# A change to a kernel

A Trainium2 kernel in raw Bass. Each change is traced through the code before it is run; then its result is given, and at the end why.

## The inputs

From the reference program:

~~~python
kernel_name = 'mk_audio_tower_d1_tok_audfeat512_r4_8bbcc0'
~~~

The reference program's inputs, by name, type and shape:

~~~text
x: float32 [8, 750, 128]
L0_tok_WQ: float32 [3, 128, 128]
L0_tok_WK: float32 [3, 128, 128]
L0_tok_WV: float32 [3, 128, 128]
L0_tok_BQ: float32 [128]
L0_tok_BK: float32 [128]
L0_tok_BV: float32 [128]
L0_attn_expand: float32 [128, 544]
L0_attn_project: float32 [256, 128]
L0_attn_position_bias_mult: float32 []
L0_ffn_router_w: float32 [64, 128]
L0_ffn_w1: float32 [512, 128]
L0_ffn_b1: float32 [512]
L0_ffn_w2: float32 [128, 512]
L0_ffn_b2: float32 [128]
~~~

## The kernel

This version passes the check below. Parts that the changes do not touch are left out, as marked.

~~~python
from contextlib import ExitStack
import concourse.bass as bass
from concourse import mybir
F32 = mybir.dt.float32
BF16 = mybir.dt.bfloat16
U32 = mybir.dt.uint32
ALU = mybir.AluOpType
ACT = mybir.ActivationFunctionType
AX = mybir.AxisListType
P = 128
B, LX = 8, 750
TAPS = 3
L = LX - TAPS + 1
NT = -(-L // P)
LP = NT * P
REST = L - (NT - 1) * P
HALF = L // 2
NH, DH = 8, 16
GH = 4
NG = NH // GH
KS = 6 * DH
KM = KS + 2
STEPS = NG * 2 * NT
LAG = 9
RING = 12
CONVS = 6
AHEAD = 6
TERMS = 6
QUARTERS = 2 * NG
QT = NT // 2
QL = QT * P
QW = (QL, L - QL)
Q_PART = (0, 0, 0, 1, 1, 2)
K_PART = (0, 1, 2, 0, 1, 0)
def rows(t):
    return P if t < NT - 1 else REST
def plain_wait(eng, sem, value):
    eng.wait_ge(sem, value)
def token_attention(nc, ctx, hall, ahead, x, wq, wk, wv, bq, bk, bv):
    def sb(name, shape, dt):
        return ctx.enter_context(nc.sbuf_tensor(name, shape, dt))
    def psum(name, shape, dt):
        return ctx.enter_context(nc.psum_tensor(name, shape, dt))
    def sem(name):
        return ctx.enter_context(nc.semaphore(name))
    w_sb = {n: sb("w_" + n, [P, TAPS, P], F32) for n in "qkv"}
    b_col = {n: sb("b_" + n, [P, 1], F32) for n in "qk"}
    bv_row = sb("bv_row", [P, P], F32)
    ident = sb("ident", [P, P], F32)
    ident_bf = sb("ident_bf", [P, P], BF16)
    warm = sb("warm", [P, 1], F32)
    warm_in = sb("warm_in", [P, 512], BF16)
    xT = sb("xT", [P, 2, LX + 2], F32)
    qk_z = sb("qk_z", [P, 2, L], F32)
    qk_e = sb("qk_e", [P, 2, L], F32)
    parts = {n: sb("parts_" + n, [P, 3, LP], BF16) for n in "qk"}
    q_rep = sb("q_rep", [KM, 2, 2, NH, QL], BF16)
    k_rep = sb("k_rep", [KM, 2, NH, LP], BF16)
    v_z = sb("v_z", [P, NT * P], F32)
    v_e = sb("v_e", [P, NT * P], F32)
    v_hat = sb("v_hat", [P, 2, NT * NH, 32], F32)
    probs = sb("probs", [P, RING, QL], F32)
    out_T = sb("out_T", [P, NG, LP], F32)
    inv_sum = sb("inv_sum", [P, 2, 4 * GH], F32)
    neg_max = sb("neg_max", [P, NH * NT], F32)
    max_parts = sb("max_parts", [P, P], BF16)
    max_T = sb("max_T", [2 * GH * QT, P], BF16)
    ps_max = psum("ps_max", [P, 2, 2, 512], F32)
    ps_st = psum("ps_st", [P, 2, 512], F32)
    ps_pv = psum("ps_pv", [P, 512], F32)
    ps_misc = psum("ps_misc", [P, 512], F32)
    warm_set = sem("a_warm_set")
    loaded = {n: sem("a_loaded_" + n) for n in "qkv"}
    ident_steps = sem("a_ident_steps")
    ident_set = sem("a_ident_set")
    ones_set = sem("a_ones_set")
    v_padded = sem("a_v_padded")
    padded = sem("a_padded")
    x_loaded = [sem(f"a_x_loaded{u}") for u in range(2)]
    p_exp = sem("p_exp")
    p_neg = sem("p_neg")
    p_hi = sem("p_hi")
    p_res = sem("p_res")
    p_mid = sem("p_mid")
    p_split = sem("p_split")
    conv_full = sem("a_conv_full")
    z_copied = sem("a_z_copied")
    z_exped = sem("a_z_exped")
    z_negd = sem("a_z_negd")
    qk_elu = sem("a_qk_elu")
    part_1 = sem("a_part_1")
    qk_resid = sem("a_qk_resid")
# ... lines 93 to 105 left out
    p_ready = sem("c_p_ready")
    pv_done = sem("c_pv_done")
    pv_copied = sem("c_pv_copied")
    o_turned = sem("c_o_turned")
# ... lines 110 to 112 left out
    PADDED = 6
    def passed(n, which):
        return 4 * n - 2 + ("q", "k", "v0", "v1").index(which) + 1
    def bank_of(n, i):
        if n == 0:
            return ps_max[:, i // 2, i % 2, :] if i < 4 else (ps_st[:, 0, :], ps_pv)[i - 4]
        return ps_st[:, 1, :] if (n, i) == (1, 1) else ps_misc
    REP = TERMS * 16
    def replicate_q(eng, n, u, t):
        eng.dma_start(q_rep[DH * t:DH * (t + 1), n % 2, u, :, :],
                      parts["q"][:, Q_PART[t], QL * u:QL * (u + 1)]).then_inc(q_rep_done[u], 16)
    def replicate_k(eng, n, g, t):
        eng.dma_start(k_rep[DH * t:DH * (t + 1), n % 2, GH * g:GH * (g + 1), :],
                      parts["k"][GH * DH * g:GH * DH * (g + 1), K_PART[t], :]).then_inc(k_rep_done[g], 16)
    def probs_step(it, s):
        cb, cs = (it, s - LAG) if s >= LAG else (it - 1, s + STEPS - LAG)
        return (cb, cs) if 0 <= cb < B else None
    def turns(it):
        return (13, 14, 16, 17) if it < B else (1, 2, LAG + 2, LAG + 3)
    def pair_slot(n):
        return (ps_max[:, 0, :, :], ps_max[:, 1, :, :], ps_st[:, :, :])[n // 2 % 3]
    @block.sync
    def _(sp):
        def load_x(n):
            sp.dma_start(xT[:, n % 2, 0:LX], x[n, :, :]).then_inc(x_loaded[n % 2], 16)
        def load_w(n, w):
            sp.dma_start(w_sb[n][:, :, :], w).then_inc(loaded[n], 16)
        load_w("q", wq)
        load_x(0)
        sp.dma_start(b_col["q"][:, :], bq.rearrange("(c o) -> c o", o=1)).then_inc(loaded["q"], 16)
        load_w("k", wk)
        sp.dma_start(b_col["k"][:, :], bk.rearrange("(c o) -> c o", o=1)).then_inc(loaded["k"], 16)
        load_w("v", wv)
        sp.dma_start(bv_row[:, :], bass.AP(tensor=bv.tensor, offset=0, ap=[[0, P], [1, P]])).then_inc(loaded["v"], 16)
        load_x(1)
        sp.wait_ge(padded, PADDED)
        for t, j in sorted(enumerate(Q_PART), key=lambda tj: tj[1]):
            sp.wait_ge((p_hi, p_mid, p_split)[j], 2)
            replicate_q(sp, 0, 0, t)
        for t in range(TERMS):
            replicate_q(sp, 0, 1, t)
        sp.wait_ge(p_split, 4)
        for t in range(TERMS):
            replicate_k(sp, 0, 1, t)
        def replicate_all_q(n):
            sp.wait_ge(qk_split, 2 * (n - 1) + 1)
            for u in range(2):
                if n > 1:
                    sp.wait_ge(p_ready, (n - 2) * 96 + 72 + 24 * u)
                for t in range(TERMS):
                    replicate_q(sp, n, u, t)
        def replicate_all_k(n):
            sp.wait_ge(qk_split, 2 * (n - 1) + 2)
            for g in range(NG):
                for t in range(TERMS):
                    replicate_k(sp, n, g, t)
        def maxima_rows(mb, k):
            g, u = k // 2, k % 2
            sp.wait_ge(mx_copied, mb * QUARTERS + k + 1)
            sp.dma_start(q_rep[KS:KM, mb % 2, u, GH * g:GH * g + GH, :], max_T[:, :]).then_inc(mx_rows, 16)
        for it in range(B):
            n = it + 1
            if it > 0:
                maxima_rows(it - 1, 3)
            maxima_rows(it, 0)
            if n < B:
                replicate_all_q(n)
            maxima_rows(it, 1)
            if n + 1 < B:
                sp.wait_ge(conv_full, CONVS * it + CONVS)
                load_x(n + 1)
            if n < B:
                replicate_all_k(n)
            maxima_rows(it, 2)
            if it == B - 1:
                ahead["load"](sp)
        maxima_rows(B - 1, 3)
    @block.gpsimd
    def _(pool):
        pool.memset(ident[:, :], 0.0).then_inc(ident_steps, 1)
        pool.wait_ge(ident_steps, 1)
        pool.affine_select(out=ident[:, :], in_=ident[:, :], compare_op=ALU.not_equal, fill=1.0, base=0,
                           pattern=[[-1, P]], channel_multiplier=1).then_inc(ident_steps, 1)
        pool.wait_ge(ident_steps, 2)
        pool.tensor_copy(ident_bf[:, :], ident[:, :]).then_inc(ident_set, 1)
        pool.wait_ge(ident_set, 1)
        pool.memset(k_rep[KS:KM, :, :, :], 1.0).then_inc(ones_set, 1)
        pool.wait_ge(ones_set, 1)
        ahead["start_scales"](pool)
        def negative(n, which):
            t = {"q": qk_e[:, 0, :], "k": qk_e[:, 1, :], "v0": v_e[:, 0:4 * P], "v1": v_e[:, 4 * P:NT * P]}[which]
            pool.wait_ge(z_exped, passed(n, which))
            pool.tensor_scalar(t, t, 1.0, -1.0, ALU.min, ALU.add).then_inc(z_negd, 1)
        def residue(n, w):
            i = "qk".index(w)
            pool.wait_ge(part_1, 2 * (n - 1) + i + 1)
            pool.tensor_tensor(qk_e[:, i, :], qk_z[:, i, :], parts[w][:, 0, 0:L], ALU.subtract).then_inc(qk_resid, 1)
        def third_part(n, w):
            i = "qk".index(w)
            pool.wait_ge(part_2, 2 * (n - 1) + i + 1)
            pool.tensor_tensor(parts[w][:, 2, 0:L], qk_e[:, i, :], parts[w][:, 1, 0:L], ALU.subtract).then_inc(qk_split, 1)
        negative(0, "v0")
        negative(0, "v1")
        for it in range(B):
            n = it + 1
            if n < B:
                for w in "qk":
                    negative(n, w)
                    residue(n, w)
                    third_part(n, w)
                negative(n, "v0")
                negative(n, "v1")
            if it == B - 1:
                ahead["constants"](pool)
            if it > 0:
                ahead["scales"](pool, it - 1, plain_wait)
        ahead["second_norm"](pool, 0, plain_wait)
        ahead["residual"](pool, 0)
    @block.scalar
    def _(act):
        act.wait_ge(ident_set, 1)
        act.activation(warm[:, :], ident[:, 0:1], ACT.Exp)
        def first_exp(i):
            w, cols = i // 2, slice(HALF * (i % 2), HALF * (i % 2) + HALF)
            if i % 2 == 0:
                act.wait_ge(loaded["qk"[w]], 32)
            act.wait_ge(conv_full, i + 1)
            act.activation(qk_e[:, w, cols], bank_of(0, i)[:, 0:HALF], ACT.Exp, bias=b_col["qk"[w]][:, 0:1]).then_inc(p_exp, 1)
        def first_high(i):
            w, cols = i // 2, slice(HALF * (i % 2), HALF * (i % 2) + HALF)
            act.wait_ge(z_copied, i + 1)
            act.copy(parts["qk"[w]][:, 0, cols], qk_z[:, w, cols]).then_inc(p_hi, 1)
        def first_middle(i):
            w, cols = i // 2, slice(HALF * (i % 2), HALF * (i % 2) + HALF)
            act.wait_ge(p_res, i + 1)
            act.copy(parts["qk"[w]][:, 1, cols], qk_e[:, w, cols]).then_inc(p_mid, 1)
        def exp_qk(n, w):
            i = "qk".index(w)
            act.wait_ge(z_copied, CONVS * n + 2 * i + 2)
            if n > 1:
                act.wait_ge(qk_split, 2 * (n - 2) + i + 1)
            else:
                act.wait_ge(p_split, 2 * i + 2)
            act.activation(qk_e[:, i, :], qk_z[:, i, :], ACT.Exp).then_inc(z_exped, 1)
        def exp_v(n, r):
            t = slice(4 * r * P, (4, NT)[r] * P)
            act.wait_ge(z_copied, CONVS * n + 5 + r)
            if n > 0:
                act.wait_ge(v_ready, 2 * (n - 1) + r + 1)
            act.activation(v_e[:, t], v_z[:, t], ACT.Exp).then_inc(z_exped, 1)
        def high_part(n, w):
            i = "qk".index(w)
            act.wait_ge(qk_elu, 2 * (n - 1) + i + 1)
            for done in (q_rep_done if w == "q" else k_rep_done):
                act.wait_ge(done, REP * n)
            act.copy(parts[w][:, 0, 0:L], qk_z[:, i, :]).then_inc(part_1, 1)
        def middle_part(n, w):
            i = "qk".index(w)
            act.wait_ge(qk_resid, 2 * (n - 1) + i + 1)
            act.copy(parts[w][:, 1, 0:L], qk_e[:, i, :]).then_inc(part_2, 1)
        def maxima_turned(mb, k):
            m = mb * QUARTERS + k
            act.wait_ge(mx_turned, m + 1)
            if m > 0:
                act.wait_ge(mx_rows, 16 * m)
            act.copy(max_T[:, :], ps_misc[0:2 * GH * QT, 0:P // 2].bitcast(BF16)).then_inc(mx_copied, 1)
        def copy_output(cb, i):
            act.wait_ge(pv_done, cb * STEPS + NT * i + NT)
            u = i % 2
            act.copy(out_T[:, i // 2, QL * u:QL * u + QW[u]], ps_pv[:, 0:QW[u]]).then_inc(pv_copied, 1)
        def between(it, s):
            n = it + 1
            if s == 0 and it > 0:
                maxima_turned(it - 1, 3)
            if s in (6, 12, 18) and it < B:
                maxima_turned(it, s // 6 - 1)
            for cb in (it - 1, it):
                i = (s + (it - cb) * STEPS - LAG - 2 - (NT - 1)) / NT
                if 0 <= cb < B and i in range(4):
                    copy_output(cb, int(i))
            if n < B:
                if s == 6:
                    middle_part(n, "q")
                if s == 11:
                    exp_v(n, 0)
                if s == 13:
                    exp_v(n, 1)
        def after(it, s):
            n = it + 1
            if it == B and s == 2:
                ahead["bias_exp"](act, 0)
            if n < B:
                if s == 0:
                    exp_qk(n, "q")
                if s == 4:
                    high_part(n, "q")
                if s == 6:
                    exp_qk(n, "k")
                if s == 10:
                    high_part(n, "k")
                if s == 11:
                    middle_part(n, "k")
        first_exp(0)
        first_high(0)
        for i in range(1, 4):
            first_exp(i)
            first_middle(i - 1)
            first_high(i)
        first_middle(3)
        act.wait_ge(padded, PADDED)
        for t, j in sorted(enumerate(K_PART), key=lambda tj: tj[1]):
            act.wait_ge((p_hi, p_mid, p_split)[j], 4)
            replicate_k(act, 0, 0, t)
        exp_v(0, 0)
        exp_v(0, 1)
        for it in range(B + 1):
            for s in range(STEPS):
                c = probs_step(it, s)
                for j in range(GH):
                    if c and (it < B or j % 2 == 0):
                        cb, cs = c
                        n, kt, w = GH * cs + j, cs % NT, QW[cs // NT % 2]
                        act.wait_ge(st_full, cb * 96 + n + (2 if it == B else 1))
                        if j == 0 and (cb > 0 or cs >= 3):
                            act.wait_ge(pv_done, cb * STEPS + cs - 2)
                        if it == B:
                            act.activation(probs[0:rows(kt), n % RING:n % RING + 2, 0:w], pair_slot(n)[0:rows(kt), :, 0:w],
                                           ACT.Exp, scale=DH ** -0.5).then_inc(p_ready, 2)
                        else:
                            act.activation(probs[0:rows(kt), n % RING, 0:w], ps_st[0:rows(kt), n % 2, 0:w], ACT.Exp,
                                           scale=DH ** -0.5).then_inc(p_ready, 1)
                    if j == 1:
                        between(it, s)
                after(it, s)
    @block.vector
    def _(dve):
        dve.memset(warm_in[:, :], 0.0625).then_inc(warm_set, 1)
        for n in "qk":
            dve.memset(parts[n][:, :, L:LP], 0.0).then_inc(padded, 1)
        dve.memset(out_T[:, :, L:LP], 1.0).then_inc(padded, 1)
        dve.memset(neg_max[:, :], 0.0).then_inc(padded, 1)
        dve.memset(max_parts[:, :], 0.0).then_inc(padded, 1)
        dve.memset(v_hat[:, :, :, DH:32], 0.0).then_inc(padded, 1)
        dve.wait_ge(padded, PADDED)
        dve.memset(v_hat[:, :, :, DH:DH + 1], 1.0).then_inc(v_padded, 1)
        def first_elu(i):
            w, cols = i // 2, slice(HALF * (i % 2), HALF * (i % 2) + HALF)
            dve.wait_ge(p_exp, i + 1)
            dve.tensor_scalar(qk_e[:, w, cols], qk_e[:, w, cols], 1.0, -1.0, ALU.min, ALU.add).then_inc(p_neg, 1)
            dve.wait_ge(p_neg, i + 1)
            dve.scalar_tensor_tensor(qk_z[:, w, cols], bank_of(0, i)[:, 0:HALF], b_col["qk"[w]][:, 0:1], qk_e[:, w, cols],
                                     ALU.add, ALU.max).then_inc(z_copied, 1)
        def first_residue(i):
            w, cols = i // 2, slice(HALF * (i % 2), HALF * (i % 2) + HALF)
            dve.wait_ge(p_hi, i + 1)
            dve.tensor_tensor(qk_e[:, w, cols], qk_z[:, w, cols], parts["qk"[w]][:, 0, cols], ALU.subtract).then_inc(p_res, 1)
        def first_third(i):
            w, cols = i // 2, slice(HALF * (i % 2), HALF * (i % 2) + HALF)
            dve.wait_ge(p_mid, i + 1)
            dve.tensor_tensor(parts["qk"[w]][:, 2, cols], qk_e[:, w, cols], parts["qk"[w]][:, 1, cols], ALU.subtract).then_inc(p_split, 1)
        def copy_qk(n, i):
            w, cols = i // 2, slice(HALF * (i % 2), HALF * (i % 2) + HALF)
            dve.wait_ge(conv_full, CONVS * n + i + 1)
            if i % 2 == 0 and n > 1:
                dve.wait_ge(qk_resid, 2 * (n - 2) + w + 1)
            dve.tensor_scalar(qk_z[:, w, cols], bank_of(n, i)[:, 0:HALF], b_col["qk"[w]][:, 0:1], None, ALU.add).then_inc(z_copied, 1)
        def copy_v(n, r):
            t, nt = slice(4 * r * P, (4, NT)[r] * P), (4, 2)[r]
            if n == 0 and r == 0:
                dve.wait_ge(loaded["v"], 32)
            dve.wait_ge(conv_full, CONVS * n + 5 + r)
            dve.tensor_tensor(v_z[:, t].rearrange("p (n d) -> p n d", d=P),
                              bank_of(n, 4 + r)[:, 0:nt * P].rearrange("p (n d) -> p n d", d=P),
                              bv_row[:, :].unsqueeze(1).broadcast_to([P, nt, P]), ALU.add).then_inc(z_copied, 1)
        def elu_qk(n, w):
            i = "qk".index(w)
            dve.wait_ge(z_negd, passed(n, w))
            dve.tensor_tensor(qk_z[:, i, :], qk_z[:, i, :], qk_e[:, i, :], ALU.max).then_inc(qk_elu, 1)
        def elu_v(n, r):
            t, nt = slice(4 * r * P, (4, NT)[r] * P), (4, 2)[r]
            dve.wait_ge(z_negd, passed(n, f"v{r}"))
            if n > 1:
                dve.wait_ge(pv_done, (n - 1) * STEPS)
            dve.tensor_tensor(v_hat[:, n % 2, 4 * r * NH:(4 * r + nt) * NH, 0:DH],
                              v_z[:, t].rearrange("p (n d) -> p n d", d=DH),
                              v_e[:, t].rearrange("p (n d) -> p n d", d=DH), ALU.max).then_inc(v_ready, 1)
        def outputs(cb, g, r):
            nt, k = (4, 2)[r], cb * 4 + 2 * g + r + 1
            dve.wait_ge(o_turned, k)
            o = ps_misc[:, 0:nt * P].rearrange("p (n d) -> p n d", d=32)
            dve.reciprocal(inv_sum[:, r, 0:nt * GH], o[:, :, DH]).then_inc(o_inv, 1)
            dve.wait_ge(o_inv, k)
            h = hall[:, cb * LP + 4 * r * P:cb * LP + (4 * r + nt) * P].rearrange("p (t c) -> p t c", c=P)
            dve.tensor_tensor(h[:, :, GH * DH * g:GH * DH * (g + 1)].rearrange("p t (n d) -> p t n d", d=DH),
                              o[:, :, 0:DH].rearrange("p (t n) d -> p t n d", t=nt),
                              inv_sum[:, r, 0:nt * GH].rearrange("p (t n) -> p t n", t=nt).unsqueeze(3).broadcast_to([P, nt, GH, DH]),
                              ALU.mult).then_inc(o_done, 1)
        def maxima(mb, k):
            m, w = mb * QUARTERS + k, GH * QT
            dve.wait_ge(sc_max, mb * 48 + 12 * k + 12)
            if m > 0:
                dve.wait_ge(mx_turned, m)
            dve.tensor_copy(max_parts[:, 0:w], neg_max[:, w * k:w * k + w]).then_inc(mx_hi, 1)
            dve.wait_ge(mx_hi, m + 1)
            dve.tensor_tensor(max_parts[:, w:2 * w], neg_max[:, w * k:w * k + w], max_parts[:, 0:w], ALU.subtract).then_inc(mx_split, 1)
        def row_max(it, n):
            g, t, j = n // 24, n % 24 // GH, n % GH
            col = ((2 * g + t // QT) * GH + j) * QT + t % QT
            dve.wait_ge(sc_full, it * 48 + n + 1)
            dve.tensor_reduce(neg_max[0:rows(t), col:col + 1], ps_max[0:rows(t), n % 2, :, 0:HALF],
                              AX.XY, ALU.max, negate=True).then_inc(sc_max, 1)
        def before(it, s):
            n = it + 1
            if n < B:
                if s == 0:
                    copy_qk(n, 1)
                if s in (3, 6):
                    copy_qk(n, 2 + (s - 3) // 3)
                if s in (10, 12):
                    copy_v(n, (s - 10) // 2)
            if s == 21 and n + 1 < B:
                copy_qk(n + 1, 0)
            if s == 0 and it > 0:
                maxima(it - 1, 3)
            if s in (6, 12, 18) and it < B:
                maxima(it, s // 6 - 1)
            if it == B and s == 2:
                ahead["repeat_weights"](dve)
                ahead["normalise"](dve, 0)
                ahead["bias_sigmoid"](dve)
            if it > 0 and s - 1 in turns(it):
                k = turns(it).index(s - 1)
                outputs(it - 1, k // 2, k % 2)
        def between(it, s):
            n = it + 1
            if n < B:
                if s == 3:
                    elu_qk(n, "q")
                if s == 9:
                    elu_qk(n, "k")
                if s in (18, 23):
                    elu_v(n, (s - 18) // 5)
            if 0 < it < B and s in (19, 20, 21, 22):
                if s == 19:
                    dve.wait_ge(o_done, it * 4)
                ahead["statistics"](dve, it - 1, plain_wait, s - 19)
        first_elu(0)
        first_residue(0)
        for i in range(1, 4):
            first_elu(i)
            first_third(i - 1)
            first_residue(i)
        first_third(3)
        copy_v(0, 0)
        copy_v(0, 1)
        copy_qk(1, 0)
        elu_v(0, 0)
        elu_v(0, 1)
        for it in range(B + 1):
            for s in range(STEPS):
                before(it, s)
                if it < B:
                    row_max(it, 2 * s)
                between(it, s)
                if it < B:
                    row_max(it, 2 * s + 1)
    @block.tensor
    def _(pe):
        held = []
        def take(reader, value):
            if held:
                pe.wait_ge(*held.pop())
            held.append((reader, value))
            return ps_misc
        def scores_T(it, cb, cs, j):
            g, qh, kt = cs // 12, cs % 12 // NT, cs % NT
            n, h = GH * cs + j, GH * g + j
            out = ps_st[:, n % 2, :]
            if it == B:
                out = pair_slot(n)[:, j % 2, :]
                if j % 2 == 0 and n < GH * (STEPS - LAG) + 4:
                    pe.wait_ge(sc_max, it * 48)
                elif j % 2 == 0:
                    pe.wait_ge(p_ready, cb * 96 + n - 4)
            elif cb > 0 or n >= 2:
                pe.wait_ge(p_ready, cb * 96 + n - 1)
            else:
                pe.wait_ge(z_copied, CONVS - 1 + 3 * n)
            if cb == 0 and n == 0:
                pe.wait_ge(ones_set, 1)
                pe.wait_ge(v_padded, 1)
            if kt == 0 and j == 0:
                pe.wait_ge(mx_rows, 16 * (cb * QUARTERS + cs // NT + 1))
            pe.matmul(out[0:rows(kt), 0:QW[qh]], k_rep[0:KM, cb % 2, h, kt * P:kt * P + rows(kt)],
                      q_rep[0:KM, cb % 2, qh, h, 0:QW[qh]], start=True, stop=True).then_inc(st_full, 1)
        def scores(it, n):
            g, t, j = n // 24, n % 24 // GH, n % GH
            h = GH * g + j
            if n >= 2 or it > 0:
                pe.wait_ge(sc_max, it * 48 + n - 1)
            else:
                pe.wait_ge(z_copied, 2 * n + 2)
            if n % 24 == 0:
                pe.wait_ge(k_rep_done[g], REP * (it + 1))
            if n in (0, GH * QT):
                pe.wait_ge(q_rep_done[t // QT], REP * (it + 1))
            for hh in range(2):
                last = pe.matmul(ps_max[0:rows(t), n % 2, hh, 0:HALF], q_rep[0:KS, it % 2, t // QT, h, t % QT * P:t % QT * P + rows(t)],
                                 k_rep[0:KS, it % 2, h, hh * HALF:hh * HALF + HALF], start=True, stop=True)
            last.then_inc(sc_full, 1)
        def apply(cb, cs):
            g, kt, w = cs // 12, cs % NT, QW[cs // NT % 2]
            pe.wait_ge(p_ready, cb * 96 + GH * cs + GH)
            if cs == 0:
                pe.wait_ge(v_ready, cb * 2 + 2)
            if kt == 0 and (cb > 0 or cs > 0):
                pe.wait_ge(pv_copied, cb * 4 + cs // NT)
            elif kt == 0:
                pe.wait_ge(z_copied, CONVS)
            for j in range(GH):
                n = GH * cs + j
                last = pe.matmul(ps_pv[32 * j:32 * j + 32, 0:w], v_hat[0:rows(kt), cb % 2, kt * NH + GH * g + j, :],
                                 probs[0:rows(kt), n % RING, 0:w], start=(kt == 0), stop=(kt == NT - 1), tile_position=(0, 32 * j))
            last.then_inc(pv_done, 1)
        def conv_tap(n, i, tap):
            if tap == 0 and n > 0 and (n, i) != (1, 1):
                take(z_copied, CONVS * n + i + 1)
            if tap == 0 and i == 0:
                pe.wait_ge(x_loaded[n % 2], 16 * (n // 2) + 16)
            if tap == 0 and n == 0 and i % 2 == 0:
                pe.wait_ge(loaded["qk"[i // 2]], 32)
            lo = tap + HALF * (i % 2)
            ins = pe.matmul(bank_of(n, i)[:, 0:HALF], w_sb["qk"[i // 2]][:, tap, :], xT[:, n % 2, lo:lo + HALF],
                            start=(tap == 0), stop=(tap == TAPS - 1))
            if tap == TAPS - 1:
                ins.then_inc(conv_full, 1)
        def conv_v(n, t):
            r = t // 4
            if t == 0 and n == 0:
                pe.wait_ge(loaded["v"], 32)
            if t % 4 == 0 and n > 0:
                take(z_copied, CONVS * n + 5 + r)
            for tap in range(TAPS):
                last = pe.matmul(bank_of(n, 4 + r)[0:rows(t), (t % 4) * P:(t % 4 + 1) * P],
                                 xT[:, n % 2, tap + t * P:tap + t * P + rows(t)],
                                 w_sb["v"][:, tap, :], start=(tap == 0), stop=(tap == TAPS - 1))
            if t in (3, NT - 1):
                last.then_inc(conv_full, 1)
        def turn_outputs(cb, g, r):
            nt = (4, 2)[r]
            bank = take(o_done, cb * 4 + 2 * g + r + 1)
            pe.wait_ge(pv_copied, cb * 4 + 2 * g + 2)
            for t in range(nt):
                last = pe.transpose(bank[:, t * P:(t + 1) * P], out_T[:, g, (4 * r + t) * P:(4 * r + t + 1) * P], ident[:, :])
            last.then_inc(o_turned, 1)
        def turn_maxima(mb, k):
            m = mb * QUARTERS + k
            bank = take(mx_copied, m + 1)
            pe.wait_ge(mx_split, m + 1)
            pe.transpose(bank[:, 0:P // 2].bitcast(BF16), max_parts[:, :], ident_bf[:, :]).then_inc(mx_turned, 1)
        def chunk(it, s):
            n = it + 1
            if n < B:
                if s < 6:
                    conv_tap(n, 2 + s // 3, s % 3)
                elif s < 12:
                    conv_v(n, s - 6)
            if n + 1 < B and s >= STEPS - AHEAD:
                conv_tap(n + 1, (s - 18) // 3, s % 3)
            if it > 0 and s in turns(it):
                k = turns(it).index(s)
                turn_outputs(it - 1, k // 2, k % 2)
        pe.wait_ge(warm_set, 1)
        for _ in range(9):
            pe.matmul(ps_pv[:, :], warm_in[:, 0:P], warm_in[:, :], start=True, stop=True)
        for i in range(4):
            for tap in range(TAPS):
                conv_tap(0, i, tap)
        for t in range(NT):
            conv_v(0, t)
        for i in range(2):
            for tap in range(TAPS):
                conv_tap(1, i, tap)
        pe.wait_ge(ident_set, 1)
        pe.wait_ge(padded, PADDED)
        for it in range(B + 1):
            for s in range(STEPS):
                c = probs_step(it, s)
                if it < B:
                    scores(it, 2 * s)
                if c:
                    scores_T(it, *c, 0)
                    scores_T(it, *c, 1)
                p = s - LAG - 2
                cb, cs = (it, p) if p >= 0 else (it - 1, p + STEPS)
                if 0 <= cb < B:
                    apply(cb, cs)
                if s == 0 and it > 0:
                    turn_maxima(it - 1, 3)
                if s in (6, 12, 18) and it < B:
                    turn_maxima(it, s // 6 - 1)
                if it < B:
                    scores(it, 2 * s + 1)
                if c:
                    scores_T(it, *c, 2)
                    scores_T(it, *c, 3)
                chunk(it, s)
QK = 16
E2 = 256
NE, CAP = 64, 128
FFN = 512
NF = FFN // P
EPS = 1e-5
NEG = -1e30
PLACES = ([("values", 0), ("values", 1), ("local", 0), ("local", 1)] + [("scores", t) for t in range(NT)]
          + [("turn3", 0), ("logits", 0), ("turn_max", 0)]
          + [("ffn1", f) for f in range(NF)] + [("ranks", 0), ("scores_T", 0), ("scores_T", 1), ("scores_T", 2), ("ffn2", 0),
             ("scores_T", 3), ("scores_T", 4), ("scores_T", 5), ("ffn2", 1), ("turn2", 0), ("attend", 0), ("qk", 0),
             ("turn_att", 0), ("qk", 1), ("project", 0)])
SLOT = {place: n % 4 for n, place in enumerate(PLACES)}
def gated_ahead(nc, ctx, hall, expand, project, pos_mult, router_T, w1_T, b1, w2_T, b2):
    def sb(name, shape, dt):
        return ctx.enter_context(nc.sbuf_tensor(name, shape, dt))
    def sem(name):
        return ctx.enter_context(nc.semaphore(name))
    expand_sb = sb("expand_sb", [P, 2 * QK + 2 * E2], F32)
    qk_w = sb("qk_w", [P, 2, 6, QK], F32)
    project_sb = sb("project_sb", [P, 2, P], F32)
    router_sb = sb("router_sb", [P, NE], F32)
    w1_sb = sb("w1_sb", [P, FFN], F32)
    w2_sb = sb("w2_sb", [P, NF, P], F32)
    b1_col = sb("b1_col", [P, NF], F32)
    b2_row = sb("b2_row", [P, P], F32)
    mult_col = sb("mult_col", [P, 1], F32)
    ident = sb("ident2", [P, P], F32)
    ident_bf = sb("ident2_bf", [P, P], BF16)
    mask_q = sb("mask_q", [P, P], BF16)
    mask_k = sb("mask_k", [P, P], BF16)
    before_bf = sb("before_bf", [P, P], BF16)
    ones_bf = sb("ones_bf", [P, P], BF16)
    expert_i = sb("expert_i", [P, NE], mybir.dt.int32)
    expert = sb("expert", [P, NE], F32)
    dist_i = sb("dist_i", [P, L], mybir.dt.int32)
    bias_fac = sb("bias_fac", [P, L], F32)
    take_out = sb("take_out", [KS, 2, 2], F32)
    half_neg = sb("half_neg", [P, NT], F32)
    mv2 = sb("mv2", [P, NT, 2], F32)
    st2 = sb("st2", [P, NT, 6], F32)
    rs = {n: sb("rs_" + n, [P, NT], F32) for n in ("v", "v2", "v3", "z", "znm", "zr", "znmr")}
    rs_all = sb("rs_all", [P, B * 3 * NT], F32)
    nx1 = sb("nx1", [P, NT, P], F32)
    nx2 = sb("nx2", [P, NT, P], F32)
    hn = sb("hn", [P, NT, P], F32)
    loaded = sem("g_loaded")
    made = sem("g_made")
    by_term = sem("g_by_term")
    biased = sem("g_biased")
    N_MADE = 26
    S = {n: sem("g_" + n) for n in ("x_stat", "x_agg", "x_pool", "x_nx1", "x_nx2", "x_hn", "x_turned")}
    def scale(n, which, t=None):
        return rs_all[:, bass.ds((n * 3 + which) * NT + (t or 0), NT if t is None else 1)]
    def load(sp):
        for dst, src in ((expand_sb[:, :], expand), (project_sb[:, :, :], project.rearrange("(a p) n -> p a n", a=2)),
                         (router_sb[:, :], router_T), (w1_sb[:, :], w1_T), (w2_sb[:, :, :], w2_T.rearrange("(f p) n -> p f n", f=NF)),
                         (b1_col[:, :], b1), (b2_row[:, :], bass.AP(tensor=b2.tensor, offset=0, ap=[[0, P], [1, P]])),
                         (mult_col[:, :], bass.AP(tensor=pos_mult.tensor, offset=0, ap=[[0, P], [1, 1]]))):
            sp.dma_start(dst, src).then_inc(loaded, 16)
    def constants(pool):
        count = [0]
        def step(ins):
            count[0] += 1
            ins.then_inc(made, 1)
            pool.wait_ge(made, count[0])
        def select(t, op, fill, base, per_partition, per_column):
            step(pool.affine_select(out=t, in_=t, compare_op=op, fill=fill, base=base,
                                    pattern=[[per_column, t.shape[-1]]], channel_multiplier=per_partition))
# ... lines 689 to 712 left out
    def bias_exp(act, k):
        if k == 0:
            act.wait_ge(made, N_MADE)
        else:
            act.wait_ge(biased, 3)
        act.activation(bias_fac[:, :], bias_fac[:, :], ACT.Exp).then_inc(biased, 1)
    def bias_sigmoid(dve):
        dve.wait_ge(biased, 1)
        dve.tensor_scalar(bias_fac[:, :], bias_fac[:, :], 1.0, None, ALU.add).then_inc(biased, 1)
        dve.wait_ge(biased, 2)
        dve.reciprocal(bias_fac[:, :], bias_fac[:, :]).then_inc(biased, 1)
    def repeat_weights(dve):
        dve.wait_ge(loaded, 16 * 8)
        for j in range(2):
            dve.tensor_copy(qk_w[:, j, :, :], expand_sb[:, QK * j:QK * j + QK].unsqueeze(1).broadcast_to([P, 6, QK])).then_inc(by_term, 1)
    def statistics(dve, n, wait_apart, part=None):
        for t in range(NT):
            if part in (None, t // 2):
                dve.bn_stats(st2[:, t, :], hall[:, bass.ds(n * LP + t * P, P)]).then_inc(S["x_stat"], 1)
        if part in (None, 3):
            wait_apart(dve, S["x_pool"], n * 8 + 8)
            wait_apart(dve, S["x_stat"], n * NT + NT)
            for t in range(NT):
                dve.bn_aggr(mv2[:, t, :], st2[:, t, :]).then_inc(S["x_agg"], 1)
    def start_scales(pool):
        pool.memset(half_neg[:, :], -0.5).then_inc(S["x_pool"], 8)
    def scales(pool, n, wait_apart):
        def step(k, ins):
            ins.then_inc(S["x_pool"], 1)
            wait_apart(pool, S["x_pool"], n * 8 + k + 9)
# ... lines 743 to 752 left out
    def second_norm(pool, n, wait_apart):
        wait_apart(pool, S["x_nx1"], n + 1)
        if not isinstance(n, int) or n > 0:
            wait_apart(pool, S["x_turned"], n)
        pool.tensor_tensor(nx2[:, :, :], nx1[:, :, :], scale(n, 2).unsqueeze(2).broadcast_to([P, NT, P]),
                           ALU.mult).then_inc(S["x_nx2"], 1)
    def normalise(dve, n):
        dve.wait_ge(S["x_pool"], n * 8 + 12)
        if not isinstance(n, int) or n > 0:
            dve.wait_ge(S["x_hn"], n)
        for t in range(NT):
            last = dve.tensor_scalar(nx1[:, t, :], hall[:, bass.ds(n * LP + t * P, P)], scale(n, 0, t),
                                     scale(n, 1, t), ALU.mult, ALU.add)
        last.then_inc(S["x_nx1"], 1)
    def residual(pool, n):
        pool.tensor_tensor(hn[:, :, :], nx1[:, :, :], hall[:, bass.ds(n * LP, LP)].rearrange("p (t c) -> p t c", c=P),
                           ALU.add).then_inc(S["x_hn"], 1)
# ... lines 770 to 779 left out
def gated_units(nc, ctx, G, hall, out):
    def sb(name, shape, dt):
        return ctx.enter_context(nc.sbuf_tensor(name, shape, dt))
    def sem(name):
        return ctx.enter_context(nc.semaphore(name))
# ... lines 785 to 804 left out
    vals = sb("vals", [P, NT, P + 1], F32)
    gel_l = sb("gel_l", [P, HALF], F32)
    localT = sb("localT", [P, LP], F32)
    nmax = sb("nmax", [P, NT], F32)
# ... lines 809 to 841 left out
    slots = ctx.enter_context(nc.psum_tensor("slots", [P, 4, 1024], F32))
    setup = sem("g_setup")
    N_SETUP = 8
    S = {n: sem("g_" + n) for n in (
# ... lines 846 to 853 left out
    def run(eng, body):
        body(-1, (True, False, False))
        body(0, (True, True, False))
        body(1, (True, True, True))
        with eng.Fori(2, B - 1) as r:
            body(r, (True, True, True))
        body(B - 1, (False, True, True))
        body(B, (False, False, True))
    def wait_apart(eng, sem, value):
        if not isinstance(value, int):
            value = eng.to_reg(value)
            eng.wait_ge(loaded, 16 * 8)
        eng.wait_ge(sem, value)
    def first(it, at):
        return isinstance(it, int) and it <= at
    @block.sync
    def _(sp):
        def body(it, stages):
            _, y, z = stages
            if y:
                wait_apart(sp, S["y_maxT"], it + 1)
                for j in range(2):
                    sp.dma_start(qk_rep[KS + j:KS + j + 1, 0, :], nmax_T[j * NT:(j + 1) * NT, :]).then_inc(S["y_rows"], 16)
            if z:
                wait_apart(sp, S["z_out"], it)
                sp.dma_start(out[bass.ds(it - 1, 1), 0:(NT - 1) * P, :].rearrange("b (t p) c -> p (b t) c", p=P),
                             y_out[:, 0:NT - 1, :]).then_inc(S["z_stored"], 16)
                sp.dma_start(out[bass.ds(it - 1, 1), (NT - 1) * P:L, :].rearrange("b p c -> p (b c)"),
                             y_out[0:REST, NT - 1, :]).then_inc(S["z_stored"], 16)
# ... lines 883 to 885 left out
    def _(pool):
        count = [0]
        def step(ins):
            count[0] += 1
            ins.then_inc(setup, 1)
            pool.wait_ge(setup, count[0])
# ... lines 892 to 900 left out
        def chain(sem, per, n, k, ins):
            ins.then_inc(sem, 1)
            wait_apart(pool, sem, n * per + k + 1)
        def body(it, stages):
# ... lines 905 to 916 left out
            if z:
# ... lines 918 to 921 left out
                pool.tensor_tensor(lg_d[:, :, 0:NE], lg[:, :, :], top[:, :, 0:1].broadcast_to([P, NT, NE]),
                                   ALU.subtract).then_inc(S["z_d"], 1)
                pool.tensor_tensor(lg_d[:, :, NE:NE + 1], top[:, :, 1:2], top[:, :, 0:1], ALU.subtract).then_inc(S["z_d"], 1)
            if x and not first(it, -1):
                G["second_norm"](pool, it + 1, wait_apart)
# ... lines 927 to 961 left out
    def _(act):
        act.wait_ge(loaded, 16 * 8)
        def body(it, stages):
            x, y, z = stages
            def local(j):
                act.wait_ge(S["x_loc"], it * 2 + j + 1)
                if j or not first(it, 0):
                    act.wait_ge(S["x_localT"], it * 2 + j)
                act.activation(gel_l[:, :], slots[:, SLOT["local", j], 512:512 + HALF], ACT.Gelu).then_inc(S["x_gel_l"], 1)
            def logits(n):
                act.wait_ge(S["z_d"], n * 2 + 2)
                if not first(it, 1):
                    act.wait_ge(S["z_p2"], n)
                act.activation(lg_e[:, :, :], lg_d[:, :, :], ACT.Exp).then_inc(S["z_e"], 1)
            if y:
                for j, (t0, nt) in enumerate(((0, 4), (4, 2))):
                    act.wait_ge(S["x_val"], it * 2 + j + 1)
                    if j or not first(it, 0):
                        act.wait_ge(S["x_vals"], it * 2 + j)
                    act.activation(gel[:, 0:nt, :], slots[:, SLOT["values", j], 0:nt * E2].rearrange("p (t c) -> p t c", c=E2)[:, :, P:E2],
# ... lines 982 to 997 left out
            if z:
                for f in range(NF):
# ... lines 1000 to 1002 left out
                    act.activation(hid[:, f, 0:L].rearrange("p (a l) -> p a l", a=2),
                                   slots[:, SLOT["ffn1", f], :].rearrange("p (a l) -> p a l", a=2)[:, :, 0:HALF],
                                   ACT.Gelu, bias=b1_col[:, f:f + 1]).then_inc(S["z_hid"], 1)
            if z and not y:
# ... lines 1007 to 1019 left out
            def split(j, second):
                n = it + 1
                if second:
                    act.wait_ge(S["x_left"], n * 2 + j + 1)
                    act.copy(part_b[:, j, :], left_a[:, j, :]).then_inc(S["x_part_b"], 1)
                    return
                act.wait_ge(S["x_qk"], n * 2 + j + 1)
                if not first(it, -1):
                    act.wait_ge(S["x_rep"], n * 2 + j - 1)
                act.copy(part_a[:, j, :].rearrange("p (a l) -> p a l", a=2),
                         slots[0:KS, SLOT["qk", j], :].rearrange("p (a l) -> p a l", a=2)[:, :, 0:HALF]).then_inc(S["x_part_a"], 1)
            if x:
                act.wait_ge(S["x_turned"], it + 2)
# ... lines 1033 to 1041 left out
        def maxima(it):
            act.wait_ge(S["y_turned_max"], it + 1)
            if not first(it, 0):
                act.wait_ge(S["y_rows"], it * 32)
            act.copy(nmax_T[:, :], slots[0:2 * NT, SLOT["turn_max", 0], 0:P // 2].bitcast(BF16)).then_inc(S["y_maxT"], 1)
        run(act, body)
    @block.vector
    def _(dve):
        def split_first(n, j):
            z_ps = slots[0:KS, SLOT["qk", j], :].rearrange("p (a l) -> p a l", a=2)[:, :, 0:HALF]
            dve.wait_ge(S["x_part_a"], n * 2 + j + 1)
            dve.scalar_tensor_tensor(left_a[:, j, :].rearrange("p (a l) -> p a l", a=2), part_a[:, j, :].rearrange("p (a l) -> p a l", a=2),
                                     take_out[:, j, 0:1], z_ps, ALU.mult, ALU.add).then_inc(S["x_left"], 1)
        def split_rest(n, j):
            dve.wait_ge(S["x_part_b"], n * 2 + j + 1)
            dve.scalar_tensor_tensor(qk_rep[0:KS, j, 0:L], part_b[:, j, :], take_out[:, j, 1:2], left_a[:, j, :],
                                     ALU.mult, ALU.add).then_inc(S["x_rep"], 1)
        def body(it, stages):
# ... lines 1060 to 1062 left out
            def maxima(t):
                dve.wait_ge(S["y_sc"], it * NT + t + 1)
                dve.tensor_reduce(nmax[0:rows(t), t:t + 1], slots[0:rows(t), SLOT["scores", t], 0:min(P * (t + 1), L)],
                                  AX.X, ALU.max, negate=True).then_inc(S["y_max"], 1)
            def values(j):
                t0, nt = ((0, 4), (4, 2))[j]
                dve.wait_ge(S["x_gel"], it * 2 + j + 1)
                dve.tensor_tensor(vals[:, t0:t0 + nt, 0:P], slots[:, SLOT["values", j], 0:nt * E2].rearrange("p (t c) -> p t c", c=E2)[:, :, 0:P],
                                  gel[:, 0:nt, :], ALU.mult).then_inc(S["x_vals"], 1)
            def transform(j):
                n, ts = it - 1, slice(3 * j, 3 * j + 3)
                dve.wait_ge(S["z_f2"], n * 2 + j + 1)
                if not first(it, 1):
                    dve.wait_ge(S["z_yg"], n)
                dve.tensor_tensor(y_b[:, ts, :], slots[:, SLOT["ffn2", j], 0:3 * P].rearrange("p (t c) -> p t c", c=P),
                                  b2_row[:, :].unsqueeze(1).broadcast_to([P, 3, P]), ALU.add).then_inc(S["z_yb"], 1)
            def local(j):
                dve.wait_ge(S["x_gel_l"], it * 2 + j + 1)
                dve.tensor_tensor(localT[:, HALF * j:HALF * j + HALF], slots[:, SLOT["local", j], 0:HALF], gel_l[:, :],
                                  ALU.mult).then_inc(S["x_localT"], 1)
            if z:
# ... lines 1084 to 1097 left out
            if y:
# ... lines 1099 to 1110 left out
                dve.wait_ge(S["y_hi"], it + 1)
                dve.tensor_tensor(nmax_parts[:, NT:2 * NT], nmax[:, :], nmax_parts[:, 0:NT], ALU.subtract).then_inc(S["y_split"], 1)
            if first(it, -1):
                G["statistics"](dve, B - 1, wait_apart)
# ... lines 1115 to 1188 left out
    def _(pe):
# ... lines 1190 to 1192 left out
        def body(it, stages):
# ... lines 1194 to 1196 left out
            if not first(it, 0):
                before = [("turn_att", 0, "y_attT", it), ("project", 0, "y_h2", it)]
                if x or y:
                    before += [("qk", j, "x_left", it * 2 + j + 1) for j in range(2)]
                for name, j, reader, value in before:
                    tenants[SLOT[name, j]] = (S[reader], value)
            def take(name, i, reader, value):
                k = SLOT[name, i]
                if k in tenants:
                    pe.wait_ge(*tenants[k])
                tenants[k] = (S[reader], value)
                return slots[:, k, :]
            def pieces(lo, hi):
                return [(a, min(b, hi)) for a, b in ((lo, 512), (512, 1024)) if a < min(b, hi)] if lo < 512 else [(lo, hi)]
            def turn(slot, src):
                for t in range(NT):
                    last = pe.transpose(slot[:, t * P:(t + 1) * P], src[:, t, :], ident[:, :])
                return last
            def ffn1(f):
                n = it - 1
                o = take("ffn1", f, "z_hid", n * NF + f + 1)
                for h in range(2):
                    last = pe.matmul(o[:, 512 * h:512 * h + HALF], w1_sb[:, f * P:(f + 1) * P], nx3T[:, h * HALF:(h + 1) * HALF],
                                     start=True, stop=True)
                last.then_inc(S["z_f1"], 1)
            def ffn2(j):
                n = it - 1
                o = take("ffn2", j, "z_yb", n * 2 + j + 1)
                if j == 0:
                    pe.wait_ge(S["z_hid"], n * NF + NF)
                for t in range(3 * j, 3 * j + 3):
                    for f in range(NF):
                        last = pe.matmul(o[:, (t % 3) * P:(t % 3 + 1) * P], hid[:, f, (t * P):(t + 1) * P], w2_sb[:, f, :],
                                         start=(f == 0), stop=(f == NF - 1))
                last.then_inc(S["z_f2"], 1)
# ... lines 1232 to 1244 left out
            def values(j):
                t0, nt = ((0, 4), (4, 2))[j]
                o = take("values", j, "x_vals", it * 2 + j + 1)
                for t in range(t0, t0 + nt):
                    c = (t - t0) * E2
                    last = pe.matmul(o[:, c:c + E2].rearrange("p (a c) -> p a c", a=2), nx2T[:, t * P:(t + 1) * P],
                                     expand_sb[:, 2 * QK:2 * QK + 2 * E2].rearrange("p (a c) -> p a c", a=2)[:, :, P:E2],
                                     start=True, stop=True)
                last.then_inc(S["x_val"], 1)
            def local(j):
                o = take("local", j, "x_localT", it * 2 + j + 1)
                for a in range(2):
                    c = 2 * QK + a * E2
                    last = pe.matmul(o[:, 512 * a:512 * a + HALF], expand_sb[:, c:c + P], nx2T[:, j * HALF:(j + 1) * HALF],
                                     start=True, stop=True)
                last.then_inc(S["x_loc"], 1)
            def scores_T(k):
                o = take("scores_T", k, "y_raw", it * NT + k + 1)
                if k == 0:
                    pe.wait_ge(S["y_rows"], it * 32 + 32)
                w = L - P * k
                for a, b in pieces(0, w):
                    diag = a == 0
                    last = pe.matmul(o[0:rows(k), a:b], qk_rep[0:KM, 1, k * P:k * P + rows(k)], qk_rep[0:KM, 0, k * P + a:k * P + b],
                                     start=True, stop=not diag)
                    if diag:
                        last = pe.matmul(o[0:rows(k), 0:rows(k)], ident_bf[0:rows(k), 0:rows(k)], mask_k[0:rows(k), 0:rows(k)],
                                         start=False, stop=True)
                last.then_inc(S["y_st"], 1)
            def qk(j):
                n = it + 1
                o = take("qk", j, "x_left", n * 2 + j + 1)
                if j == 0:
                    pe.wait_ge(S["x_nx2T"], n + 1)
                for h in range(2):
                    last = pe.matmul(o[0:KS, 512 * h:512 * h + HALF], qk_w[:, j, :, :].rearrange("p a c -> p (a c)"),
                                     nx2T[:, h * HALF:(h + 1) * HALF], start=True, stop=True)
                last.then_inc(S["x_qk"], 1)
            if y:
# ... lines 1284 to 1343 left out
            if x:
                qk(0)
            if y:
                o = take("turn_att", 0, "y_attT", it + 1)
                pe.wait_ge(S["y_norm"], it + 1)
                turn(o, att).then_inc(S["y_turned"], 1)
            if x:
                qk(1)
            if y:
                o = take("project", 0, "y_h2", it + 1)
# ... lines 1354 to 1361 left out
def build(nc, x, wq, wk, wv, bq, bk, bv, expand, project, pos_mult, router_T, w1_T, b1, w2_T, b2, out):
    with ExitStack() as whole:
        hall = whole.enter_context(nc.sbuf_tensor("hall", [P, B * LP], F32))
        ahead = gated_ahead(nc, whole, hall, expand, project, pos_mult, router_T, w1_T, b1, w2_T, b2)
        with ExitStack() as ctx:
            token_attention(nc, ctx, hall, ahead, x, wq, wk, wv, bq, bk, bv)
        with ExitStack() as ctx:
            gated_units(nc, ctx, ahead, hall, out)
def kernel(**inputs):
# ... lines 1371 to 1373 left out
    def plain(name):
        return np.ascontiguousarray(inputs[name])
# ... lines 1376 to 1393 left out
    args = [nc.dram_tensor(n, a.shape, mybir.dt.from_np(a.dtype), kind="ExternalInput").ap() for n, a in arrays.items()]
    args.append(nc.dram_tensor("out_h", (B, L, P), F32, kind="ExternalOutput").ap())
# ... lines 1396 to 1398 left out
~~~

## The check

Each version is built for the chip and then run in the instruction-level simulator with its race detector on. The run must end, and the outputs must be finite and agree with the reference within bounds. A version can fail by a data race, a semaphore race, a deadlock, NaN or inf, wrong values, a read of memory that it has not written, or a refusal by the build. The simulator fills memory that was never written with NaN and refuses most reads of bytes that still belong to an earlier tile.

## Change 1, to the kernel above

~~~diff
--- before.py
+++ after.py
@@ -22,7 +22,7 @@
 KM = KS + 2
 STEPS = NG * 2 * NT
 LAG = 9
-RING = 12
+RING = 16
 CONVS = 6
 AHEAD = 6
 TERMS = 6
@@ -196,6 +196,13 @@
         pool.wait_ge(ident_steps, 2)
         pool.tensor_copy(ident_bf[:, :], ident[:, :]).then_inc(ident_set, 1)
         pool.wait_ge(ident_set, 1)
+        def first_third(i):
+            w, cols = i // 2, slice(HALF * (i % 2), HALF * (i % 2) + HALF)
+            pool.wait_ge(p_mid, i + 1)
+            pool.tensor_tensor(parts["qk"[w]][:, 2, cols], qk_e[:, w, cols], parts["qk"[w]][:, 1, cols], ALU.subtract).then_inc(p_split, 1)
+        for i in range(4):
+            first_third(i)
+        pool.wait_ge(p_split, 4)
         pool.memset(k_rep[KS:KM, :, :, :], 1.0).then_inc(ones_set, 1)
         pool.wait_ge(ones_set, 1)
         ahead["start_scales"](pool)
@@ -333,8 +340,8 @@
                         cb, cs = c
                         n, kt, w = GH * cs + j, cs % NT, QW[cs // NT % 2]
                         act.wait_ge(st_full, cb * 96 + n + (2 if it == B else 1))
-                        if j == 0 and (cb > 0 or cs >= 3):
-                            act.wait_ge(pv_done, cb * STEPS + cs - 2)
+                        if j == 0 and (cb > 0 or cs >= 4):
+                            act.wait_ge(pv_done, cb * STEPS + cs - 3)
                         if it == B:
                             act.activation(probs[0:rows(kt), n % RING:n % RING + 2, 0:w], pair_slot(n)[0:rows(kt), :, 0:w],
                                            ACT.Exp, scale=DH ** -0.5).then_inc(p_ready, 2)
@@ -366,10 +373,6 @@
             w, cols = i // 2, slice(HALF * (i % 2), HALF * (i % 2) + HALF)
             dve.wait_ge(p_hi, i + 1)
             dve.tensor_tensor(qk_e[:, w, cols], qk_z[:, w, cols], parts["qk"[w]][:, 0, cols], ALU.subtract).then_inc(p_res, 1)
-        def first_third(i):
-            w, cols = i // 2, slice(HALF * (i % 2), HALF * (i % 2) + HALF)
-            dve.wait_ge(p_mid, i + 1)
-            dve.tensor_tensor(parts["qk"[w]][:, 2, cols], qk_e[:, w, cols], parts["qk"[w]][:, 1, cols], ALU.subtract).then_inc(p_split, 1)
         def copy_qk(n, i):
             w, cols = i // 2, slice(HALF * (i % 2), HALF * (i % 2) + HALF)
             dve.wait_ge(conv_full, CONVS * n + i + 1)
@@ -460,9 +463,7 @@
         first_residue(0)
         for i in range(1, 4):
             first_elu(i)
-            first_third(i - 1)
             first_residue(i)
-        first_third(3)
         copy_v(0, 0)
         copy_v(0, 1)
         copy_qk(1, 0)
@@ -605,7 +606,8 @@
                     scores_T(it, *c, 1)
                 p = s - LAG - 2
                 cb, cs = (it, p) if p >= 0 else (it - 1, p + STEPS)
-                if 0 <= cb < B:
+                if 0 <= cb < B and cs % 2 == 1:
+                    apply(cb, cs - 1)
                     apply(cb, cs)
                 if s == 0 and it > 0:
                     turn_maxima(it - 1, 3)
~~~

### Trace

1. Hunks in order.
   - `RING` goes from 12 to 16. This alters the shape of `probs` and every `n % RING`.
   - On gpsimd, `first_third(0..3)` is added between the wait on `ident_set` and the memset of `k_rep[KS:KM]`, followed by `pool.wait_ge(p_split, 4)`. It reads `qk_e` and `parts[..][:, 1]`, writes `parts[..][:, 2]`, waits on `p_mid` and increments `p_split`.
   - On scalar, the guard before an exp becomes `cs >= 4` with `pv_done >= cb * STEPS + cs - 3`.
   - On vector, `first_third` and its four calls disappear, and the `p_mid` waits go with them.
   - On tensor, `apply` runs in pairs `cs - 1, cs` when `cs` is odd. This touches `ps_pv`, `pv_done`, and the waits on `p_ready`, `v_ready`, `pv_copied` and `z_copied`.

2. Space. `probs` grows from 12·384·4 = 18432 to 16·384·4 = 24576 bytes a partition. The large residents of the first phase are `q_rep` 24576, `k_rep` 24576, `probs` 24576, `v_hat` 12288, `parts` 9216, `out_T` 6144, `xT` 6016, `qk_z` and `qk_e` 11968, `v_z` and `v_e` 6144, `w_sb` 4608, and about 3150 in small tensors. That is about 133260. `hall` adds 24576, and the printed tensors of `gated_ahead` add about 27330. The total is near 185170, against about 208 KiB = 212992 usable by the Trainium skill's SBUF page. Some lines of `gated_ahead` are left out. The printed part leaves more than 27000 bytes, and the growth is 6144.

3. Ring slots. Step `cs` fills n = 4cs..4cs+3, so its slots were last held by step cs-4. For cb = 0, cs = 3 the slots are 12..15, which are fresh, so no wait is due. For cs = 4 the slots are 0..3 and the wait is `pv_done >= 1`, meaning step 0 is applied. A middle trip, cb = 3, cs = 0, waits for 72 - 3 = 69, which covers global step 68 = 72 - 4. Its slots are 0..3. Step 20 of cb = 2 has n = 80, and 80 % 16 = 0, so the slots match across the batch border because 96 % 16 = 0. The last trip, cb = 7, cs = 23, waits for 188, covering global step 187 = 191 - 4. The new guard exactly matches the depth of 16.

4. Paired exps at it = B write `n % RING:n % RING + 2` with n even, so at most slots 14:16. The slice stays in bounds. The j = 2 write needs no wait of its own, since `pv_done` is incremented by the last of four matmuls of a step, and the skill's TensorE page says matmuls complete in program order.

5. Does the pairing drop or repeat a step? In PE iteration s, cs = s - 11, or s + 13 for the previous batch. It is odd when s is even. For it = 0: s = 11 gives cs 0 and nothing; s = 12 applies 0 and 1; s = 22 applies 10 and 11. For it = 1: s = 0 applies 12 and 13 of batch 0; s = 10 applies 22 and 23; s = 12 starts batch 1. For it = B: s = 10 applies 22 and 23 of batch 7, and later cb = B is refused. Since 24 is even, no pair spans a batch. Order and count are the old ones.

6. Can the delay of an even step lock PE and ACT? ACT exponentiates step cs in iteration cs + 9 and needs steps up to cs - 4 applied. If cs - 4 is odd, PE applied it in iteration cs + 7; if even, in cs + 8. Both precede cs + 9. In the other direction, PE in iteration s needs `p_ready` through step s - 11, which ACT finishes in iteration s - 2. That work itself needs applies through s - 15. `scores_T` j = 0 in iteration s waits for exps already issued. Each dependence points backward, so this loop has no cycle.

7. `copy_output(cb, i)` waits for 6i + 6 steps and runs in ACT iteration 6i + 16, which is even. There PE applies cs = 6i + 5, after `scores_T` j = 0 and 1, which is what ACT consumes before `between`. The timing is unchanged. Next, `apply` with kt = 0 has cs = 6i + 6, issued first in the pair of iteration 6i + 18, and waits for `pv_copied` of cb·4 + i + 1. So could the second of a pair overwrite an output not yet copied? kt = 0 always falls on an even cs, and its own wait precedes both.

8. Other readers of `pv_done`: `elu_v(n, r)` waits for (n-1)·24, reached in PE iteration (n-1, 10), while DVE asks at s = 18. `turn_outputs` at it = B uses iterations 1, 2, 11 and 12. The first two need copies i = 0 and 1 from the preceding `it`, and the last two need i = 3, copied at s = 10. These waits are met.

9. Moved `first_third`. Inputs: ACT's `first_middle(i)` waits for `p_res` i + 1 and then increments `p_mid`. Pool's wait for `p_mid` i + 1 therefore covers both DVE's residue in `qk_e` and ACT's part 1. Operands are fp32 and bf16 in SBUF giving bf16, the same form as `third_part` on Pool, with no PSUM operand. Names `w`, `cols`, `HALF`, `p_mid` and `parts` are in scope.

10. Who overwrites those bytes next? `exp_qk(1, w)` writes `qk_e` after `p_split` 2i + 2, which is 2 for q and 4 for k. `middle_part(1, ..)` writes part 1 only after `qk_resid`, which Pool produces later, past its own `wait_ge(p_split, 4)`. `third_part` is on Pool past the same wait. DMA readers of part 2 wait for `p_split` 2 or 4. Pool is now the sole incrementer, in order 1..4, so no wait can be met by mixed increments.

11. Startup cycle? ACT begins on `ident_set`, which Pool gives before the new block. Pool waits for `p_mid` 1..4, which ACT produces from `p_exp`, `p_res` and `z_copied`; DVE supplies those without waiting on Pool. ACT's later wait for `p_split` 4 in `replicate_k` comes after `first_middle(3)`. Then `exp_v(0, ..)` feeds `negative(0, "v0")`, and `elu_v(0, 0)` waits for `z_negd` 1. `ones_set` comes later, yet PE asks for it only at `scores_T` n = 0 in s = 9, and nothing Pool awaits before it depends on it. The chain is open.

12. The removed `p_mid` waits on DVE had also confirmed that residues finished. Is `copy_qk(1, 0)`, which overwrites `qk_z[:, 0, 0:374]`, still ordered after the residue 0 read? `first_elu(2)` waits for `p_exp` 3, and ACT issues that exp after `first_middle(0)`, which waited for `p_res` 1. `first_elu(3)` likewise covers residue 1, before `copy_qk(1, 1)`. For residues 2 and 3, `copy_qk(1, 2)` in s = 3 follows `row_max(0, 0)`, whose `sc_full` stems from `k_rep_done[0]`, which stems from `p_split` 4. ACT's own reads in `first_high` are covered by the kept `p_hi` waits.

13. Left-out parts of the body, `scales` and `constants` are not judged; the printed changes do not reach into them. No fault was found. The riskiest new access is the reuse of a `probs` slot under delayed paired applies, closed by `act.wait_ge(pv_done, cb * STEPS + cs - 3)` with 96 % 16 = 0. The forecast is that the version passes.

Verdict before the run: it passes the check (chance of passing: 93 in 100).

### Result

The version passed the check. It also gave the right result on a Trainium2 chip.

## Why change 1 passed

A near version failed with a data race:

~~~text
RaceCondition: Serialization hazard (Pool instruction with Q7 core 6 writing SBUF partitions 96-111 then Pool instruction with Q7 core 0 writing SBUF partitions 96-111): the earlier instruction is Pool instruction #12 and engine Pool is only synchronized with Pool instructions through #8 when the current instruction issues; two Q7 cores both reading, or both writing, the same 16 SBUF partitions at the same time can corrupt data and hang the Pool engine (seen on trn2 hardware). Make the Pool engine wait for the earlier instruction's completion before it issues the current one.
Earlier instruction:
[cut]
~~~

From that version to this one:

~~~diff
--- before.py
+++ after.py
@@ -203,4 +203,5 @@
         for i in range(4):
             first_third(i)
+        pool.wait_ge(p_split, 4)
         pool.memset(k_rep[KS:KM, :, :, :], 1.0).then_inc(ones_set, 1)
         pool.wait_ge(ones_set, 1)
~~~

The easiest place to break was Pool's new start-up block. `first_third(3)` writes `parts["k"][:, 2, cols]` on all 128 partitions, so Q7 core 6 serves 96-111. The next compute instruction is `pool.memset(k_rep[KS:KM, :, :, :], 1.0)` with `KS` = 96. Cores are counted from the operand's start partition, so there core 0 serves 96-111. The buffers differ, but the partitions are shared by two cores.

The line `pool.wait_ge(p_split, 4)` holds the memset until all four subtractions have completed. The near version lacks only that line. Its message names core 6, then core 0, both writing 96-111, with Pool "only synchronized with Pool instructions through #8". Pool instruction #12 is likely `first_third(3)`, and the current one likely the memset. The rule on two cores comes from the message. The Trainium skill's GPSIMD page adds that consecutive Pool instructions are no barrier between cores. The earlier kernel had `pool.wait_ge(ident_set, 1)` directly before the memset and no `first_third` on Pool.

The four `first_third` calls all start at partition 0, so each core keeps its own partitions. The ring also holds: step cs reuses the slots of step cs-4, and `cb * STEPS + cs - 3` requires exactly that step applied.

The trace in hindsight. The forecast was right, but the deciding risk went unexamined. Steps 9 to 11 cleared operands, later writers and cycles. Step 10 used `wait_ge(p_split, 4)` only for later writers of part 1 and part 2. No step compared `first_third(3)`, start partition 0, with the memset at 96 on the same engine. Step 13 instead ranked the `probs` slots riskiest; the near version failed at the Pool pair.

One detail of step 11 is false: DVE supplies `p_res` and `z_copied`, but `p_exp` is incremented by ACT's own `first_exp`. The chain stays open, since `first_exp` waits only on `loaded` and `conv_full`. The other steps hold. Recounted: 185170 bytes, waits 69 and 188, PE iterations cs + 7 and cs + 8, copies at 6i + 16.

The space total in step 2 leaned on left-out lines of `gated_ahead`, as it said; the result settles that doubt, and with it the paired applies and start-up order.

To carry over. When work is moved onto Pool, compare the start partitions of each added instruction and its Pool neighbours, even where the buffers differ. If a 16-partition block passes to another Q7 core, look for a wait on the earlier instruction's completion.
